# A change to a kernel

A Trainium2 kernel in raw Bass. Each change is traced through the code before it is run; then its result is given, and at the end why.

## The inputs

The reference program's inputs, by name, type and shape:

~~~text
L0_attn_hidden_states: float32 [8, 512, 128]
L0_attn_W_in: float32 [128, 256]
L0_attn_W_xproj: float32 [128, 40]
L0_attn_W_dt: float32 [8, 128]
L0_attn_b_dt: float32 [128]
L0_attn_A_log: float32 [128, 16]
L0_attn_D: float32 [128]
L0_attn_W_out: float32 [256, 128]
L0_attn_K_x: float32 [128, 1, 4]
L0_attn_b_x: float32 [128]
L0_attn_K_z: float32 [128, 1, 4]
L0_attn_b_z: float32 [128]
L0_ffn_router_w: float32 [16, 128]
L0_ffn_bias: float32 [16]
L0_ffn_gate_w: float32 [16, 128, 128]
L0_ffn_up_w: float32 [16, 128, 128]
L0_ffn_down_w: float32 [16, 128, 128]
L0_ffn_sh_gate_w: float32 [128, 256]
L0_ffn_sh_up_w: float32 [128, 256]
L0_ffn_sh_down_w: float32 [256, 128]
~~~

## The kernel

This version passes the check below. Parts that the changes do not touch are left out, as marked.

~~~python
import numpy as np
import concourse.bass as bass
from concourse import mybir
from collections import namedtuple
from contextlib import ExitStack
FP32 = mybir.dt.float32
F32R = mybir.dt.float32r
ALU = mybir.AluOpType
ACT = mybir.ActivationFunctionType
AX = mybir.AxisListType
P = 128
# ... lines 12 to 17 stand in the diff
GROUPS, TOP_EXPERTS, TOP_GROUPS = 4, 4, 2
EPG = E // GROUPS
ROUTE_SCALE = 2.5
NS, RANK, TAPS = 16, 8, 4
EPS = 1e-5
LAG = 4
ACTS = 3
C_SLOTS = 8
PARTS = 2
PAIRS = NS // 2
ALL_PAIRS = BATCH * PAIRS
RING = 4
# ... lines 30 to 33 left out
def need(eng, sem, n):
    if n > 0:
        eng.wait_ge(sem, n)
class Steps:
    def __init__(self, eng, sem, base):
        self.eng, self.sem, self.base, self.n = eng, sem, base, 0
    def do(self, ins):
        ins.then_inc(self.sem, 1)
        self.n += 1
    def settle(self):
        need(self.eng, self.sem, self.base + self.n)
def program(nc, x_in, w_in, w_xproj, w_dt, b_dt, a_log, d_skip, w_out, k_x, b_x, k_z, b_z,
            router_w, route_bias, gate_w, up_w, down_w, sh_gate_w, sh_up_w, sh_down_w, out):
    ctx = ExitStack()
    with ctx:
        def sb(name, shape, dt=FP32):
            return ctx.enter_context(nc.sbuf_tensor(name, shape, dt))
        x_sb = sb("x_sb", [P, BATCH, TT, D])
        ident = sb("ident", [P, P])
# ... lines 53 to 62 left out
        bank = [ctx.enter_context(nc.psum_tensor(f"bank{n}", [P, 2, SEQ], FP32)) for n in range(4)]
        router_sb = sb("router_sb", [P, E])
        bias_sb = sb("bias_sb", [P, E])
        sel_n_row = sb("sel_n_row", [P, NS])
        before = sb("before", [P, GROUPS, GROUPS])
        same_tile = sb("same_tile", [P, 2 * TT, E])
        xt = sb("xt", [P, 2, SEQ])
        x_parts = sb("x_parts", [P, 2, 2, SEQ], F32R)
        x_hi, x_lo = x_parts[:, :, 0], x_parts[:, :, 1]
        sg = sb("sg", [P, 2, SEQ])
        act = sb("act", [P, ACTS, SEQ])
        with nc.sbuf_tensor("states", [P, 2, 2, SEQ], FP32) as states:
            pass
        act_hi = sb("act_hi", [P, LAG, SEQ], F32R)
        with nc.sbuf_tensor("z_third", [P, SEQ], FP32) as z_third:
# ... lines 78 to 84 stand in the diff
        th = sb("th", [P, 2 * TT, E])
        score = sb("score", [P, 2 * TT, E])
        biased = sb("biased", [P, 2 * TT, E])
        pair_sum = sb("pair_sum", [P, 2 * TT * GROUPS, 6])
        g_score = sb("g_score", [P, 2 * TT, GROUPS])
        g_ge = sb("g_ge", [P, 2 * TT, GROUPS, GROUPS])
        g_gt = sb("g_gt", [P, 2 * TT, GROUPS, GROUPS])
        g_rank = sb("g_rank", [P, 2 * TT * GROUPS])
        g_in = sb("g_in", [P, 2 * TT * GROUPS])
        masked = sb("masked", [P, 2 * TT, E])
        top8 = sb("top8", [P, 2 * TT, 8])
        above = sb("above", [P, 2 * TT, E])
        tied = sb("tied", [P, 2 * TT, E])
        n_above = sb("n_above", [P, 2 * TT])
# ... lines 99 to 105 stand in the diff
        w_bc = sb("w_bc", [P, 2, 2 * NS])
        w_xp_t = sb("w_xp_t", [RANK, P])
        w_dt_sb = sb("w_dt_sb", [RANK, P])
        w_delta = sb("w_delta", [P, P])
        w_out_sb = sb("w_out_sb", [P, 2, D])
        b_x_sb = sb("b_x_sb", [P, 1])
        b_z_sb = sb("b_z_sb", [P, 1])
        b_dt_sb = sb("b_dt_sb", [P, 1])
        d_sb = sb("d_sb", [P, 1])
        a_log_sb = sb("a_log_sb", [P, NS])
        a_neg = sb("a_neg", [P, NS])
        log_consts = sb("log_consts", [P, 2 * len(LOG1P)])
        sel_n = sb("sel_n", [P, NS], F32R)
        x_pad = sb("x_pad", [P, SEQ + TAPS - 1])
        u = sb("u", [P, 3, SEQ])
        z = sb("z", [P, 2, SEQ])
        delta = sb("delta", [P, 2, SEQ])
        du = sb("du", [P, 2, SEQ])
        bc_parts = sb("bc_parts", [P, 2, SEQ], F32R)
        y_sb = sb("y_sb", [P, SEQ])
# ... lines 126 to 129 left out
        f1 = Ffn(nc, ctx, shared, 0, setup, norm, c_dram[0], None)
        mamba = Mamba(nc, ctx, shared, setup, norm, c2_dram, f1)
        f2 = Ffn(nc, ctx, shared, 1, setup, norm, c_dram[1], out)
        f1.after, f2.mamba = mamba, mamba
        with nc.Block() as block:
            @block.sync
            def _(sp):
                setup.load(sp)
                f1.load_weights_of_rows(sp)
                mamba.load_c(sp)
                f2.load_weights_of_rows(sp)
            @block.gpsimd
            def _(pool):
# ... lines 143 to 145 left out
                head = mamba.pool_head(pool)
# ... lines 147 to 152 left out
                for g, _ in enumerate(mamba.pool_pairs(pool)):
# ... lines 154 to 158 left out
            def _(ae):
                f1.act_front(ae)
                head = mamba.act_head(ae)
# ... lines 162 to 171 left out
                for g, _ in enumerate(mamba.act_pairs(ae)):
                    if g in FRONT_ACT:
# ... lines 174 to 180 left out
            def _(dve):
                setup.dve_consts(dve)
                f1.dve_front(dve)
                head = mamba.dve_head(dve)
# ... lines 185 to 190 left out
                for g, _ in enumerate(mamba.dve_pairs(dve)):
                    if g == 1:
                        f1.dve_last(dve, mamba.y_acc)
# ... lines 194 to 197 left out
                tail = mamba.dve_tail(dve)
# ... lines 199 to 203 left out
            def _(pe):
                f1.pe_front(pe)
                head = mamba.pe_head(pe)
# ... lines 207 to 211 left out
                mamba.pe_between(pe)
                front = f2.pe_front_pieces(pe)
                for g, _ in enumerate(mamba.pe_pairs(pe)):
                    if g in FRONT_PE:
                        next(front)
                tail = mamba.pe_tail(pe)
# ... lines 218 to 220 left out
                        next(tail)
                        next(tail)
                    if g == 1:
                        next(tail)
                f2.pe_last(pe)
HEAD_DVE = (101, 102, 104, 126, 127, 129, 134, 135, 136, 137)
HEAD_POOL = (102, 127, 129)
HEAD_ACT = (105, 106, 109, 113, 117, 120, 124, 125, 128, 131, 132, 133, 135, 137)
# ... lines 229 to 236 stand in the diff
    def __init__(self, nc, ctx, m):
        self.nc, self.m = nc, m
        def sem(name):
            return ctx.enter_context(nc.semaphore(name))
        self.x_loaded = [sem("x_first"), sem("x_second"), sem("x_rest")]
        self.router_loaded, self.bias_loaded, self.small_loaded = (
            sem("router_loaded"), sem("bias_loaded"), sem("small_loaded"))
        self.experts_loaded = [sem(f"experts_loaded{n}") for n in range(len(self.CHUNKS))]
# ... lines 245 to 250 left out
    def load(self, sp):
        m = self.m
        x_sb, stage, x_in = m["x_sb"], m["stage"], m["x_in"]
        def load_x(a, b, done):
            sp.dma_start(x_sb[:, a:b], x_in[a:b].rearrange("b (t p) d -> p b t d", p=P)).then_inc(done, 16)
        load_x(0, 1, self.x_loaded[0])
        sp.dma_start(m["router_sb"][:, :], m["router_w"]).then_inc(self.router_loaded, 16)
        for n, ((a, b), done) in enumerate(zip(self.CHUNKS, self.experts_loaded)):
# ... lines 259 to 264 left out
            for part, src in enumerate(srcs):
                sp.dma_start(stage[:, a:b, part, :], src).then_inc(done, 16)
            if n == 0:
                load_x(1, 2, self.x_loaded[1])
                sp.dma_start(m["bias_sb"][:, :], m["route_bias"].partition_broadcast(P)
# ... lines 270 to 279 left out
        for dst, src in small:
            sp.dma_start(dst, src).then_inc(self.small_loaded, 16)
# ... lines 282 to 286 left out
    def pool_first(self, pool):
        nc, m = self.nc, self.m
        nc.gpsimd.memset(m["ident"][:], 0.0).then_inc(self.idents, 1)
# ... lines 290 to 293 left out
        nc.gpsimd.affine_select(out=m["ident"][:], in_=m["ident"][:], compare_op=ALU.not_equal, fill=1.0, base=0,
# ... lines 295 to 300 left out
        for part in range(PARTS):
            steps.settle()
            steps.do(nc.gpsimd.affine_select(out=row[:], in_=row[:], compare_op=ALU.not_equal, fill=1.0,
                                             base=-part * 2 * NS, pattern=[[-1, NS]], channel_multiplier=1))
        assert steps.n == self.SELECTS
        for v in (m["x_pad"][:, 0:1], m["x_pad"][:, SEQ + 1:SEQ + TAPS - 1], m["bc_parts"][:].bitcast(FP32)):
# ... lines 307 to 322 left out
    def act_high_parts(self, ae, n):
        a, b = self.CHUNKS[n]
        ae.wait_ge(self.experts_loaded[n], 48)
        self.nc.scalar.activation(self.m["w_hi"][:, a:b], self.m["stage"][:, a:b], ACT.Copy
                                  ).then_inc(self.hi_done, 1)
    def act_selector(self, ae):
        m = self.m
        ae.wait_ge(self.selects, self.SELECTS)
        self.nc.scalar.activation(m["sel_n"][:], m["sel_n_row"][:], ACT.Copy).then_inc(self.selector_done, 1)
    def pool_taps(self, pool, n):
        m = self.m
        h, k = divmod(n, TAPS)
        self.wait_small(pool)
        self.nc.gpsimd.tensor_tensor(m["w_tap"][:, h, k, :], m["w_in_sb"][:, h, :], m["taps_row"][:, h, :, k],
                                     ALU.mult).then_inc(self.taps_done, 1)
    def dve_consts(self, dve):
# ... lines 339 to 344 stand in the diff
            zero.do(nc.vector.memset(m["log_consts"][:, 2 * n:2 * n + 1], a))
            zero.do(nc.vector.memset(m["log_consts"][:, 2 * n + 1:2 * n + 2], b))
        zero.settle()
        zero.do(nc.vector.memset(m["same_tile"][:, :, 0:1], 0.0))
        zero.settle()
    def pe_delta_weight(self, pe, step, f1):
        nc, m = self.nc, self.m
        if step == 0:
            self.wait_small(pe)
            f1.onto_misc(pe, self.xp_act, 1)
            nc.tensor.transpose(f1.misc[0:RANK, 0:P], m["w_xp"][:, 0:RANK], m["ident"][:, :]).then_inc(self.xp_pe, 1)
        else:
            f1.onto_misc(pe, self.xp_act, 2)
            nc.tensor.matmul(f1.misc[:, 0:P], m["w_xp_t"][:, :], m["w_dt_sb"][:, :], start=True,
                             stop=True).then_inc(self.xp_pe, 1)
    def act_delta_weight(self, ae, step, misc):
        nc, m = self.nc, self.m
        ae.wait_ge(self.xp_pe, step + 1)
        dst, src = (m["w_xp_t"][:, :], misc[0:RANK, 0:P]) if step == 0 else (m["w_delta"][:, :], misc[:, 0:P])
        nc.scalar.activation(dst, src, ACT.Copy).then_inc(self.xp_act, 1)
# ... lines 365 to 370 left out
class Norm:
    ROW_STEPS = 2 * TT
    def __init__(self, nc, ctx, m):
        self.nc, self.m = nc, m
        def sem(name):
            return ctx.enter_context(nc.semaphore(f"norm_{name}"))
        self.step, self.mv_ready, self.var_ready, self.rstd_ready = (
            sem("step"), sem("mv_ready"), sem("var_ready"), sem("rstd_ready"))
        self.shift_ready, self.xn_ready, self.xt_ready = sem("shift_ready"), sem("xn_ready"), sem("xt_ready")
    def dve_stats(self, dve, r):
        nc, m = self.nc, self.m
        q, steps = r % 2, Steps(dve, self.step, r * TT)
        for t in range(TT):
            steps.do(nc.vector.bn_stats(m["stats"][:, q, t, :], m["x_sb"][:, r % BATCH, t, :]))
    def dve_aggregate(self, dve, r):
        nc, m = self.nc, self.m
        dve.wait_ge(self.step, (r + 1) * TT)
        for t in range(TT):
            last = nc.vector.bn_aggr(m["mean_var"][:, r % 2, t, :], m["stats"][:, r % 2, t, :])
        last.then_inc(self.mv_ready, 1)
    def pool_root(self, pool, r, rows):
        nc, m = self.nc, self.m
        q = slice(r % 2, r % 2 + rows)
        pool.wait_ge(self.mv_ready, r + rows)
        need(pool, self.xn_ready, r - 2 + rows)
        nc.gpsimd.tensor_scalar(m["var_eps"][:, q, :], m["mean_var"][:, q, :, 1], EPS, None, ALU.add
                                ).then_inc(self.var_ready, rows)
        pool.wait_ge(self.var_ready, r + rows)
        nc.gpsimd.tensor_tensor(m["rstd"][:, q, :], m["var_eps"][:, q, :], m["minus_half"][:, q, :], ALU.pow
                                ).then_inc(self.rstd_ready, rows)
    def dve_shift(self, dve, r, rows):
        nc, m = self.nc, self.m
        q = slice(r % 2, r % 2 + rows)
        dve.wait_ge(self.rstd_ready, r + rows)
        nc.vector.scalar_tensor_tensor(m["shift"][:, q, :], m["mean_var"][:, q, :, 0], -1.0, m["rstd"][:, q, :],
                                       ALU.mult, ALU.mult).then_inc(self.shift_ready, rows)
    def act_apply(self, ae, r):
# ... lines 408 to 410 left out
        need(ae, self.xt_ready, r - 1)
        for t in range(TT):
            last = nc.scalar.activation(m["xn"][:, q, t, :], m["x_sb"][:, r % BATCH, t, :], ACT.Identity,
                                        scale=m["rstd"][:, q, t:t + 1], bias=m["shift"][:, q, t:t + 1])
        last.then_inc(self.xn_ready, 1)
    def pe_transpose(self, pe, r, dst):
        nc, m = self.nc, self.m
        pe.wait_ge(self.xn_ready, r + 1)
# ... lines 419 to 429 stand in the diff
        self.c_dram, self.out, self.first = c_dram, out, p * 2 * BATCH
        bank = m["bank"]
        self.h_bank, self.u_bank, self.s_bank = bank[0], bank[1], bank[2]
        self.acc, self.misc = bank[3][:, 0, :], bank[3][:, 1, :]
        self.misc_reader = None
        self.mamba = self.after = None
        def sem(name):
            return ctx.enter_context(nc.semaphore(f"f{p + 1}_{name}"))
        self.h_ready, self.u_ready, self.sg_ready, self.w_done = (
            sem("h_ready"), sem("u_ready"), sem("sg_ready"), sem("w_done"))
        self.act_ready, self.hi_ready, self.lo_ready, self.down_done = (
            sem("act_ready"), sem("hi_ready"), sem("lo_ready"), sem("down_done"))
        self.acc_read, self.ot_ready, self.x_added = sem("acc_read"), sem("ot_ready"), sem("x_added")
# ... lines 443 to 450 stand in the diff
        self.spread_ready = sem("spread_ready") if out is None else None
        self.scratch = self.s_bank[:, 1, :] if out is None else self.acc
    def route_score(self, r, rows):
        nt = rows * TT
        if r == 0:
            return self.scratch[:, 0:nt * E].rearrange("p (t e) -> p t e", t=nt)
        return self.m["score"][:, TT * (r % 2):TT * (r % 2) + nt]
    def step_of(self, g):
        for r, at in reversed(self.PAIRED[self.p].items()):
            if at <= g < at + 2 * NE:
                return r, g - at
        return None, None
    def steps_of(self, r):
        return QUICK if self.p == 0 and r == 2 else SLOW
    def rows_before(self, r):
        if self.p:
            return r // 2
        return r if r < 2 else 1 + r // 2
# ... lines 469 to 480 stand in the diff
                need(sp, self.w_done, r * E + e - C_SLOTS + 1)
                sp.dma_start(m["c_ring"][:, e % C_SLOTS, :], self.c_dram[r, e].partition_broadcast(P)
                             ).then_inc(self.c_loaded[e % C_SLOTS], 16)
                if e == 4 and r % 2 == 0 and r >= 2:
                    store_row(r + 1)
                if rows is not None and r and e == E - 4:
                    sp.wait_ge(self.x_added, r)
                    sp.dma_start(rows[r - 1], m["x_sb"][:, r - 1]).then_inc(self.stored, 16)
            if r == 0 or r % 2 and r + 1 < BATCH:
                store_row(r + 1)
        if rows is not None:
            sp.wait_ge(self.x_added, BATCH)
            sp.dma_start(rows[BATCH - 1], m["x_sb"][:, BATCH - 1]).then_inc(self.stored, 16)
            sp.wait_ge(self.stored, 16 * BATCH)
# ... lines 495 to 508 left out
    def pool_blocks(self, pool):
        m = self.m
        for i in range(BATCH):
            for k in range(NE):
                g = i * NE + k
                if self.mamba and g == 0:
                    pool.wait_ge(self.mamba.out_ready, BATCH - 2)
# ... lines 516 to 519 left out
                r, step = self.step_of(g)
                if step == 1:
# ... lines 522 to 525 left out
    def act_copy_xt(self, ae, r):
        nc, m = self.nc, self.m
        ae.wait_ge(self.norm.xt_ready, self.first + r + 1)
        need(ae, self.x_lo_ready, r - 1)
        nc.scalar.activation(m["xt"][:, r % 2], self.misc, ACT.Copy).then_inc(self.xt_copied, 1)
    def act_high_x(self, ae, r):
        nc, m = self.nc, self.m
        ae.wait_ge(self.xt_copied, r + 1)
        nc.scalar.activation(m["x_hi"][:, r % 2], m["xt"][:, r % 2], ACT.Copy).then_inc(self.x_hi_ready, 1)
    def act_scores(self, ae, r, rows):
        nc, m = self.nc, self.m
        b, tiles = self.rows_before(r), slice(TT * (r % 2), TT * (r % 2 + rows))
        flat = lambda v: v[:, tiles].rearrange("p t e -> p (t e)")
        ae.wait_ge(self.logits_ready, b + 1)
        nc.scalar.activation(flat(m["th"]), self.misc[:, 0:rows * TT * E], ACT.Tanh, scale=0.5
                             ).then_inc(self.tanh_ready, 1)
# ... lines 542 to 552 stand in the diff
        self.nc.scalar.activation(self.m["out_t"][:, :], self.acc, ACT.Copy, scale=0.5).then_inc(self.acc_read, 1)
    def act_front(self, ae):
        norm, setup = self.norm, self.setup
        self.nc.scalar.preload_act_table_set("silu_and_others")
        norm.act_apply(ae, self.first)
        self.act_copy_xt(ae, 0)
        self.act_high_x(ae, 0)
        setup.act_high_parts(ae, 0)
# ... lines 561 to 563 left out
    def act_front_pieces(self, ae):
        norm = self.norm
        norm.act_apply(ae, self.first)
        yield
        norm.act_apply(ae, self.first + 1)
        yield
        self.act_copy_xt(ae, 0)
        yield
        self.act_copy_xt(ae, 1)
        yield
# ... lines 574 to 583 stand in the diff
        if self.p:
            nc.scalar.preload_act_table_set("silu_and_others")
        for i in range(BATCH):
            for k in range(NE):
                g = i * NE + k
                ae.wait_ge(self.h_ready, g + 1)
                if k < NSH or self.p == 0 and g < NSH + 2:
                    need(ae, self.act_ready, g - 1)
                    nc.scalar.activation(m["sg"][:, g % 2], self.h_bank[:, g % 2], ACT.Silu
                                         ).then_inc(self.sg_ready, 1)
                else:
                    if self.mamba and g == NSH:
                        ae.wait_ge(self.mamba.y_ready, BATCH)
                    if self.mamba and g == NSH + 1:
                        ae.wait_ge(self.mamba.x_added, BATCH)
                    need(ae, self.w_done, i * E + k - NSH - 1)
                    if self.p == 0 and g == 5:
# ... lines 601 to 608 stand in the diff
                    if self.mamba and j in (0, 2):
                        ae.wait_ge(self.mamba.sum_done, ALL_PAIRS - RING + 1 + j // 2)
                    nc.scalar.activation(m["act_hi"][:, j % LAG], m["act"][:, j % ACTS], ACT.Copy
                                         ).then_inc(self.hi_ready, 1)
                if i and k == LAG - 1:
                    self.act_read_acc(ae, i - 1)
                if self.p == 0 and g == 1:
# ... lines 616 to 623 stand in the diff
                    norm.act_apply(ae, self.first + r + at.apply.index(step))
                if step in at.copy:
# ... lines 626 to 633 stand in the diff
    def act_last(self, ae):
        self.act_read_acc(ae, BATCH - 1)
    def dve_route(self, dve, r, rows):
        nc, m = self.nc, self.m
        b, nt = self.rows_before(r), rows * TT
        tiles = slice(TT * (r % 2), TT * (r % 2) + nt)
        s = Steps(dve, self.route_step, self.FIRST_STEPS + (b - 1) * self.ROUTE_STEPS if b else 0)
        (biased, pair_sum, g_score, g_ge, g_gt, masked, top8, above, tied, n_above, tie_at, picked, total) = (
# ... lines 642 to 648 stand in the diff
            biased_too = masked = part(1)
            g_ge = part(2).rearrange("p t (g h) -> p t g h", g=GROUPS)
            tied = part(2)
            g_rank, total_too = rest(GROUPS), self.scratch[:, 2 * nt * E:2 * nt * E + nt]
            g_score_too, n_above, weighted = rest(GROUPS).rearrange("p (t g) -> p t g", t=nt), rest(1), part(3)
        else:
            biased_too, g_score_too, weighted, total_too = biased, g_score, picked, total
        flat = lambda a: a.rearrange("p t e -> p (t e)")
# ... lines 657 to 659 left out
        s.do(nc.vector.tensor_tensor(biased, score, m["bias_sb"][:].unsqueeze(1).broadcast_to([P, nt, E]), ALU.add))
        s.settle()
        if r == 0:
            s.do(nc.vector.tensor_tensor(biased_too, score, m["bias_sb"][:].unsqueeze(1).broadcast_to([P, nt, E]),
                                         ALU.add))
            s.settle()
        b4, b4_too, at = grouped(biased), grouped(biased_too), 0
        for gap in range(1, EPG):
            n = EPG - gap
            s.do(nc.vector.tensor_tensor(pair_sum[:, :, at:at + n], b4[:, :, 0:n], b4_too[:, :, gap:EPG], ALU.add))
            at += n
# ... lines 671 to 676 left out
        other = g_score.unsqueeze(2).broadcast_to([P, nt, GROUPS, GROUPS])
        own = g_score_too.unsqueeze(3).broadcast_to([P, nt, GROUPS, GROUPS])
# ... lines 679 to 682 left out
        s.do(nc.vector.tensor_tensor(g_ge, g_ge, m["before"][:].unsqueeze(1).broadcast_to([P, nt, GROUPS, GROUPS]),
# ... lines 684 to 693 left out
        g_in_e = g_in.unsqueeze(2).broadcast_to([P, nt * GROUPS, EPG])
# ... lines 695 to 699 left out
        for t in range(nt):
            last = nc.vector.max(top8[:, t, :], masked[:, t, :])
            if t == TT - 1 and nt > TT:
                yield
        s.do(last)
        yield
        s.settle()
        fourth = top8[:, :, TOP_EXPERTS - 1:TOP_EXPERTS].broadcast_to([P, nt, E])
# ... lines 708 to 716 left out
        s.do(nc.vector.tensor_tensor(tie_at, tie_at, n_above.unsqueeze(2).broadcast_to([P, nt, E]), ALU.add))
# ... lines 718 to 723 left out
        s.settle()
        s.do(nc.vector.tensor_tensor(weighted, picked, score, ALU.mult))
        yield
        s.settle()
        s.do(nc.vector.tensor_reduce(total_too, weighted, AX.X, ALU.add))
        s.settle()
        s.do(nc.vector.tensor_scalar(total_too, total_too, 1e-20, None, ALU.add))
        yield
# ... lines 732 to 741 stand in the diff
        for r in range(2):
            setup.wait_row(dve, r)
            norm.dve_stats(dve, r)
            norm.dve_aggregate(dve, r)
            norm.dve_shift(dve, r, 1)
        setup.dve_low_part(dve, 0)
        dve.wait_ge(setup.bias_loaded, 16)
        dve.wait_ge(setup.idents, 4)
# ... lines 750 to 767 left out
    def dve_blocks(self, dve):
        nc, m, norm = self.nc, self.m, self.norm
        routing = self.dve_route(dve, 1, 1) if self.p == 0 else None
        for i in range(BATCH):
            for k in range(NE):
                g, e = i * NE + k, k - NSH
                dve.wait_ge(self.sg_ready, g + 1)
                if k >= NSH:
                    w = i * E + e
                    silu, weight = self.s_bank[:, g % 2], m["c_ring"][:, e % C_SLOTS, :]
                    if self.p == 0 and w < 2:
                        silu, weight = m["sg"][:, g % 2], (self.misc, self.acc)[w]
                        dve.wait_ge(self.spread_ready, w + 1)
# ... lines 781 to 783 left out
                    need(dve, self.act_ready, g - 1)
                    nc.vector.tensor_tensor(m["sg"][:, g % 2], silu, weight,
                                            ALU.mult).then_inc(self.w_done, 1)
                dve.wait_ge(self.u_ready, g + 1)
                if k >= NSH:
                    dve.wait_ge(self.w_done, w + 1)
                need(dve, self.lo_ready, g - ACTS + 1)
                nc.vector.tensor_tensor(m["act"][:, g % ACTS], m["sg"][:, g % 2], self.u_bank[:, g % 2],
                                        ALU.mult).then_inc(self.act_ready, 1)
                r, step = self.step_of(g)
                if i and k == 6:
# ... lines 795 to 801 stand in the diff
                if step in (0, 1):
                    norm.dve_stats(dve, self.first + r + step)
                if step in (1, 2):
                    norm.dve_aggregate(dve, self.first + r + step - 1)
                if step == 4:
                    norm.dve_shift(dve, self.first + r, 2)
                if step is not None:
                    route = self.steps_of(r).route
                    if step == min(route):
                        routing = self.dve_route(dve, r, 2)
                    for _ in range(route.get(step, 0)):
                        next(routing, None)
                yield
    def onto_misc(self, pe, sem, n):
        if self.misc_reader:
            pe.wait_ge(*self.misc_reader)
        self.misc_reader = sem, n
    def pe_transpose_xn(self, pe, r):
        self.onto_misc(pe, self.xt_copied, r + 1)
        self.norm.pe_transpose(pe, self.first + r, self.misc)
    def pe_logits(self, pe, r, rows):
        nc, m = self.nc, self.m
        self.onto_misc(pe, self.tanh_ready, self.rows_before(r) + 1)
        pe.wait_ge(self.xt_copied, r + rows)
        for n in range(rows * TT):
            q, t = (r + n // TT) % 2, n % TT
# ... lines 828 to 847 stand in the diff
        pe.wait_ge(self.lo_ready, j + 1)
        if k == 0:
            need(pe, self.acc_read, i)
            if self.p == 0 and i == 0:
                pe.wait_ge(self.w_done, 2)
            if self.mamba and i == 0:
                pe.wait_ge(self.mamba.rows_copied, 2 * BATCH)
        hi, lo = m["w_hi"][:, k, 2, :], m["w_lo"][:, k, 2, :]
        first, last = k == 0, k == NE - 1
        nc.tensor.matmul(self.acc, hi, m["act_hi"][:, j % LAG], start=first, stop=False, skip_group_check=True)
        nc.tensor.matmul(self.acc, lo, m["act_hi"][:, j % LAG], start=False, stop=False, skip_group_check=True)
        nc.tensor.matmul(self.acc, hi, m["act_lo"][:, j % LAG], start=False, stop=last,
                         skip_group_check=True).then_inc(self.down_done, 1)
    def pe_transpose_out(self, pe, i, dst):
        nc, m = self.nc, self.m
        pe.wait_ge(self.acc_read, i + 1)
        for t in range(TT):
            last = nc.tensor.transpose(dst[:, t * P:(t + 1) * P], m["out_t"][:, t * P:(t + 1) * P], m["ident"][:, :])
        last.then_inc(self.ot_ready, 1)
    def pe_product(self, pe, dst, n, g):
# ... lines 868 to 872 left out
        nc.tensor.matmul(dst, m["w_hi"][:, k, n, :], x_hi, start=True, stop=False)
        nc.tensor.matmul(dst, m["w_lo"][:, k, n, :], x_hi, start=False, stop=False)
        if k == 0:
            pe.wait_ge(self.x_lo_ready, i + 1)
        return nc.tensor.matmul(dst, m["w_hi"][:, k, n, :], x_lo, start=False, stop=True)
    def pe_front(self, pe):
        pe.wait_ge(self.setup.idents, 4)
        self.pe_transpose_xn(pe, 0)
        pe.wait_ge(self.setup.router_loaded, 16)
        self.pe_logits(pe, 0, 1)
    def pe_front_pieces(self, pe):
        mamba = self.mamba
        pe.wait_ge(mamba.soft_act, mamba.SQUARES + (BATCH - 2) * mamba.ACT_SOFT + 2)
        self.pe_transpose_xn(pe, 0)
        yield
# ... lines 888 to 895 stand in the diff
            for k in range(NE):
                g = i * NE + k
                if self.p == 0 and i == 0:
                    self.setup.pe_wait_parts(pe, k)
                if self.mamba and g == 0:
                    pe.wait_ge(self.mamba.scan_done, ALL_PAIRS - 1)
                need(pe, self.sg_ready, g - 1)
                self.pe_product(pe, self.h_bank[:, g % 2], 0, g).then_inc(self.h_ready, 1)
                if i and k < LAG:
                    self.pe_down(pe, g - LAG)
                if self.mamba and g == 0:
                    pe.wait_ge(self.mamba.scan_done, ALL_PAIRS)
                need(pe, self.act_ready, g - 1)
                self.pe_product(pe, self.u_bank[:, g % 2], 1, g).then_inc(self.u_ready, 1)
                if k >= LAG:
                    self.pe_down(pe, g - LAG)
# ... lines 912 to 924 stand in the diff
                r, step = self.step_of(g)
                at = self.steps_of(r)
                if step in at.turn:
# ... lines 928 to 935 stand in the diff
            self.pe_down(pe, j)
        self.onto_misc(pe, self.x_added, BATCH)
        self.pe_transpose_out(pe, BATCH - 1, self.misc)
class Mamba:
    ACT_SOFT, POOL_SOFT = 11, 5
    SQUARES = 7
    SOFT_PIECES = (0, 0, 0, 2, 2, 2, 0, 0)
    def __init__(self, nc, ctx, m, setup, norm, c_dram, f1):
        self.nc, self.m, self.setup, self.norm, self.c_dram, self.f1 = nc, m, setup, norm, c_dram, f1
        bank = m["bank"]
        self.b_bank = bank[0], bank[1]
        self.y_acc, self.misc = bank[2][:, 0, :], bank[2][:, 1, :]
        self.front = bank[3]
        room = m["stage"][:].rearrange("p a b c -> p (a b c)")
        size = 2 * SEQ
        self.decay = room[:, 0:RING * size].rearrange("p (a s l) -> p a s l", a=RING, s=2)
        self.staged = room[:, RING * size:(RING + 2) * size].rearrange("p (a s l) -> p a s l", a=2, s=2)
        assert (RING + 2) * size + SEQ <= NE * 3 * P
        sg, act = m["sg"], m["act"]
        last = room[:, (RING + 2) * size:(RING + 2) * size + SEQ]
# ... lines 956 to 962 stand in the diff
        self.xt_copied, self.conv_x, self.conv_z = sem("xt_copied"), sem("conv_x"), sem("conv_z")
        self.u_gated, self.z_gated, self.raw_copied = sem("u_gated"), sem("z_gated"), sem("raw_copied")
        self.bc_ready, self.dt_ready = sem("bc_ready"), sem("dt_ready")
        self.rows_copied, self.parts_ready, self.c_stored = sem("rows_copied"), sem("parts_ready"), sem("c_stored")
        self.c_loaded = [sem(f"c_loaded{n}") for n in range(RING)]
        self.soft_act, self.soft_mul, self.du_ready = sem("soft_act"), sem("soft_mul"), sem("du_ready")
        self.b_ready, self.decay_ready, self.zeroed = sem("b_ready"), sem("decay_ready"), sem("zeroed")
        self.in_done, self.scan_done, self.mul_done, self.sum_done = (
# ... lines 971 to 977 left out
    def load_c(self, sp):
        m = self.m
        for i in range(BATCH):
            sp.wait_ge(self.rows_copied, 2 * (i + 1))
            sp.dma_start(self.c_dram[i], self.bc_rows[NS:2 * NS, :]).then_inc(self.c_stored, 16)
            sp.wait_ge(self.c_stored, 16 * (i + 1))
            for n in range(PAIRS):
                g = i * PAIRS + n
                if g < RING:
                    sp.wait_ge(self.f1.w_done, BATCH * E - C_SLOTS + 2 * g + 2)
                need(sp, self.mul_done, g - RING + 1)
                slot = m["c_ring"][:, 2 * (n % RING):2 * (n % RING) + 2, :]
                sp.dma_start(slot.rearrange("p s l -> p (s l)"),
                             self.c_dram[i, 2 * n:2 * n + 2].rearrange("s l -> (s l)").partition_broadcast(P)
                             ).then_inc(self.c_loaded[n % RING], 16)
    def pool_low_rows(self, pool, r):
        pool.wait_ge(self.rows_copied, 2 * (r + 1))
        low = self.m["bc_parts"][0:2 * NS, r % 2, :]
        self.nc.gpsimd.tensor_tensor(low, self.bc_rows[0:2 * NS, :], low.bitcast(FP32),
                                     ALU.subtract).then_inc(self.parts_ready, 1)
# ... lines 998 to 1038 left out
    def act_copy_xt(self, ae, r, src):
        ae.wait_ge(self.norm.xt_ready, BATCH + r + 1)
        need(ae, self.conv_z, r)
        self.nc.scalar.activation(self.m["x_pad"][:, 1:SEQ + 1], src, ACT.Copy).then_inc(self.xt_copied, 1)
    def act_raw(self, ae, r, h, src):
        ae.wait_ge(self.conv_z if h else self.conv_x, r + 1)
        dst = self.z_rows[r] if h else self.m["u"][:, r]
        self.nc.scalar.activation(dst, src, ACT.Copy).then_inc(self.raw_copied, 1)
# ... lines 1047 to 1056 left out
        if r == 2:
            ae.wait_ge(self.raw_copied, 4)
            for z in self.z_rows[0:2]:
                nc.scalar.activation(z, z, ACT.Gelu, bias=m["b_z_sb"][:, 0:1]).then_inc(self.z_gated, 1)
        ae.wait_ge(self.conv_z, r + 1)
        nc.scalar.activation(self.z_rows[r % 3], self.front[:, 1, :], ACT.Gelu, bias=m["b_z_sb"][:, 0:1]
                             ).then_inc(self.z_gated, 1)
        nc.scalar.preload_act_table_set("exp_and_others")
# ... lines 1065 to 1072 stand in the diff
                             ).then_inc(self.rows_copied, 1)
        nc.scalar.activation(self.bc_rows[0:4 * NS, :], src[0:4 * NS, :], ACT.Copy).then_inc(self.rows_copied, 1)
    def act_soft(self, ae, r, src, then=None):
        nc, m = self.nc, self.m
        absolute, relu, e, factors = self.soft_bufs if r else self.first_bufs
        s = Steps(ae, self.soft_act, self.SQUARES + (r - 1) * self.ACT_SOFT if r else 0)
        ae.wait_ge(self.dt_ready, r + 1)
        need(ae, self.du_ready, r)
        s.do(nc.scalar.activation(absolute, src, ACT.Abs, bias=m["b_dt_sb"][:, 0:1]))
        s.do(nc.scalar.activation(relu, src, ACT.Relu, bias=m["b_dt_sb"][:, 0:1]))
# ... lines 1083 to 1085 left out
        s.do(nc.scalar.activation(e, absolute, ACT.Exp, scale=-1.0))
# ... lines 1087 to 1103 left out
    def act_decays(self, ae, g):
        nc, m = self.nc, self.m
        i, n = divmod(g, PAIRS)
        need(ae, self.scan_done, g - RING + 1)
# ... lines 1108 to 1111 left out
        for s in range(2):
            nc.scalar.activation(self.decay[:, g % RING, s, 1:SEQ], m["delta"][:, i % 2, 1:SEQ], ACT.Exp,
                                 scale=m["a_neg"][:, 2 * n + s:2 * n + s + 1]).then_inc(self.decay_ready, 1)
    def act_head(self, ae):
        misc = self.f1.misc
# ... lines 1117 to 1205 left out
    def dve_input(self, dve, g):
# ... lines 1207 to 1212 left out
        nc.vector.tensor_tensor(b, m["du"][:, i % 2].unsqueeze(1).broadcast_to([P, 2, SEQ]), b,
                                ALU.mult).then_inc(self.in_done, 1)
    def dve_skip_term(self, dve, i):
        m = self.m
        dve.wait_ge(self.sum_done, (i + 1) * PAIRS)
        need(dve, self.out_ready, i)
# ... lines 1219 to 1225 left out
    def dve_pairs(self, dve):
# ... lines 1227 to 1230 left out
        for i in range(BATCH):
            for n in range(PAIRS):
# ... lines 1233 to 1235 left out
                need(dve, self.sum_done, g - RING + 1)
# ... lines 1237 to 1258 left out
    def pe_conv(self, pe, r, h, taps, dst):
        nc, m = self.nc, self.m
        pe.wait_ge(self.xt_copied, r + 1)
        for k in taps:
            last = nc.tensor.matmul(dst, m["w_tap"][:, h, k, :], m["x_pad"][:, k:k + SEQ],
                                    start=(k == 0), stop=(k == TAPS - 1))
        if TAPS - 1 in taps:
            last.then_inc(self.conv_z if h else self.conv_x, 1)
    def pe_bc(self, pe, r, dst):
        m = self.m
        pe.wait_ge(self.u_gated, r + 1)
        self.nc.tensor.matmul(dst[0:4 * NS, :], m["w_bc"][:].rearrange("p a b -> p (a b)"), m["u"][:, r % 3],
                              start=True, stop=True).then_inc(self.bc_ready, 1)
    def pe_delta(self, pe, r, dst):
        m = self.m
        self.nc.tensor.matmul(dst, m["w_delta"][:, :], m["u"][:, r % 3], start=True,
                              stop=True).then_inc(self.dt_ready, 1)
    def pe_spread(self, pe, g):
        m = self.m
        i, n = divmod(g, PAIRS)
        need(pe, self.scan_done, g - 1)
        if n == 0:
            pe.wait_ge(self.parts_ready, i + 1)
        for s in range(2):
            last = self.nc.tensor.matmul(self.b_bank[g % 2][:, s, :], m["sel_n"][:, 2 * n + s:2 * n + s + 1].broadcast_to([P, P]),
                                         m["bc_parts"][:, i % 2, :], start=True, stop=True)
        last.then_inc(self.b_ready, 1)
    def pe_add_states(self, pe, g):
# ... lines 1287 to 1289 left out
        if n == 0:
            need(pe, self.y_ready, i)
        pe.wait_ge(self.mul_done, g + 1)
        for s in range(2):
            last = self.nc.tensor.matmul(self.y_acc, self.m["ident"][:, :], self.state(g).rearrange(
                "p s l -> p s l")[:, s, :], start=(n == 0 and s == 0), stop=(n == PAIRS - 1 and s == 1), skip_group_check=True)
        last.then_inc(self.sum_done, 1)
    def pe_project_out(self, pe, i, tiles):
# ... lines 1298 to 1300 left out
        for t in tiles:
            cols = slice(t * P, (t + 1) * P)
            nc.tensor.matmul(self.misc[:, cols], m["y_sb"][:, cols], m["w_out_sb"][:, 0, :], start=True, stop=False)
            last = nc.tensor.matmul(self.misc[:, cols], self.z_rows[i % 3][:, cols], m["w_out_sb"][:, 1, :], start=False,
                                    stop=True)
        if TT - 1 in tiles:
            last.then_inc(self.out_ready, 1)
    def pe_first_conv(self, pe, r, h):
        self.f1.onto_misc(pe, self.raw_copied, 2 * r + h + 1)
# ... lines 1310 to 1313 left out
    def pe_head(self, pe):
        f1, misc = self.f1, self.f1.misc
        f1.onto_misc(pe, self.xt_copied, 1)
# ... lines 1317 to 1322 left out
        f1.onto_misc(pe, self.xt_copied, 2)
# ... lines 1324 to 1326 left out
        f1.onto_misc(pe, self.rows_copied, 2)
        self.pe_bc(pe, 0, misc)
        yield
        f1.onto_misc(pe, self.soft_act, 2)
# ... lines 1331 to 1333 left out
    def pe_between(self, pe):
        f1 = self.f1
# ... lines 1336 to 1343 left out
        pe.wait_ge(f1.w_done, BATCH * E)
        self.norm.pe_transpose(pe, BATCH + 2, self.misc)
        f1.pe_transpose_out(pe, BATCH - 1, self.y_acc)
    def pe_pairs(self, pe):
        front = self.front
        for i in range(BATCH):
            for n in range(PAIRS):
# ... lines 1351 to 1355 left out
                if n == 0 and i + 1 < BATCH:
# ... lines 1357 to 1360 left out
                    need(pe, self.z_gated, i + 2 if i else 0)
# ... lines 1362 to 1375 left out
                if n == 4 and i:
                    need(pe, self.xt_copied, min(i + 3, BATCH))
                    self.pe_project_out(pe, i - 1, range(TT))
                if n == 6 and i + 3 < BATCH:
                    need(pe, self.x_added, i)
# ... lines 1381 to 1394 left out
def kernel(**inputs):
# ... lines 1396 to 1410 left out
    args.append(nc.dram_tensor("out_0", (BATCH, SEQ, D), FP32, kind="ExternalOutput").ap())
# ... lines 1412 to 1414 left out
~~~

## The check

Each version is built for the chip and then run in the instruction-level simulator with its race detector on. The run must end, and the outputs must be finite and agree with the reference within bounds. A version can fail by a data race, a semaphore race, a deadlock, NaN or inf, wrong values, a read of memory that it has not written, or a refusal by the build. The simulator fills memory that was never written with NaN and refuses most reads of bytes that still belong to an earlier tile.

## Change 1, to the kernel above

~~~diff
--- before.py
+++ after.py
@@ -12,6 +12,7 @@
 D = 128
 BATCH, SEQ = 8, 512
 TT = SEQ // P
+Q = 32
 E, NSH = 16, 2
 NE = E + NSH
 BLOCKS = BATCH * NE
@@ -78,7 +79,8 @@
             pass
         act_lo = sb("act_lo", [P, LAG, SEQ], F32R)
         out_t = sb("out_t", [P, SEQ])
-        c_rows = sb("c_rows", [4 * NS, 2, SEQ])
+        c_rows = sb("c_rows", [P, 2, P])
+        bc_rows = sb("bc_rows", [4 * NS, SEQ])
         c_ring = sb("c_ring", [P, C_SLOTS, SEQ])
         c_dram = nc.dram_tensor("c_dram", (2, BATCH, E, SEQ), FP32, kind="Internal").ap()
         c2_dram = nc.dram_tensor("c2_dram", (BATCH, NS, SEQ), FP32, kind="Internal").ap()
@@ -99,7 +101,7 @@
         tie_at = sb("tie_at", [P, 2 * TT, E])
         picked = sb("picked", [P, 2 * TT, E])
         total = sb("total", [P, 2 * TT])
-        comb = sb("comb", [P, 2 * TT, E])
+        comb = sb("comb", [P, 2 * TT, Q])
         w_in_sb = sb("w_in_sb", [P, 2, P])
         w_tap = sb("w_tap", [P, 2, TAPS, P])
         w_xp = sb("w_xp", [P, RANK])
@@ -229,8 +231,8 @@
 HEAD_PE = (108, 111, 112, 115, 116, 119, 122, 123, 127, 130, 133, 134)
 FRONT_DVE = {41: 1, 43: 1, 45: 1, 54: 2, 55: 2, 56: 2, 57: 2, 58: 2, 59: 1, 60: 1, 61: 1}
 FRONT_POOL = (44, 58)
-FRONT_ACT = (46, 48, 50, 52, 54, 56, 62)
-FRONT_PE = (49, 51, 52, 61)
+FRONT_ACT = (46, 48, 50, 52, 54, 56)
+FRONT_PE = (49, 51, 52)
 class Setup:
     CHUNKS = [(0, NSH), (NSH, 6), (6, 10), (10, 14), (14, NE)]
     SELECTS = 1 + PARTS
@@ -339,6 +341,7 @@
         nc, m = self.nc, self.m
         zero = Steps(dve, self.consts, 0)
         zero.do(nc.vector.memset(m["same_tile"][:], 1.0))
+        zero.do(nc.vector.memset(m["comb"][:], 0.0))
         for n, (a, b) in enumerate(LOG1P):
             if n == len(LOG1P) - 1:
                 b *= LOG1P_SCALE
@@ -419,11 +422,12 @@
         for t in range(TT):
             last = nc.tensor.transpose(dst[:, t * P:(t + 1) * P], m["xn"][:, r % 2, t, :], m["ident"][:, :])
         last.then_inc(self.xt_ready, 1)
-Prep = namedtuple("Prep", "apply turn copy logits scores route comb_turn comb_copy")
-SLOW = Prep((6, 7), (8, 10), (9, 11), 13, 14, {15 + n: 1 for n in range(13)}, (30, 32), (31, 33))
-QUICK = Prep((5, 6), (7, 9), (8, 10), 12, 13, {14 + n: 2 for n in range(7)}, (23, 25), (24, 26))
+Prep = namedtuple("Prep", "apply turn copy logits scores route")
+SLOW = Prep((6, 7), (8, 10), (9, 11), 13, 14, {15 + n: 1 for n in range(14)})
+QUICK = Prep((5, 6), (7, 9), (8, 10), 12, 13, {14 + n: 2 for n in range(7)})
 class Ffn:
     FIRST_STEPS, ROUTE_STEPS = 27, 25
+    STORED = 16 * P // Q
     PAIRED = {2: 9, 4: 37, 6: 73}, {2: 1, 4: 37, 6: 73}
     def __init__(self, nc, ctx, m, p, setup, norm, c_dram, out):
         self.nc, self.m, self.p, self.setup, self.norm = nc, m, p, setup, norm
@@ -443,8 +447,7 @@
         self.xt_copied, self.logits_ready, self.tanh_ready, self.score_ready = (
             sem("xt_copied"), sem("logits_ready"), sem("tanh_ready"), sem("score_ready"))
         self.x_hi_ready, self.x_lo_ready = sem("x_hi_ready"), sem("x_lo_ready")
-        self.comb_ready, self.ct_ready, self.ct_copied, self.ct_stored = (
-            sem("comb_ready"), sem("ct_ready"), sem("ct_copied"), sem("ct_stored"))
+        self.comb_ready, self.ct_turned, self.ct_stored = sem("comb_ready"), sem("ct_turned"), sem("ct_stored")
         self.c_loaded = [sem(f"c_loaded{n}") for n in range(C_SLOTS)]
         self.route_step = sem("route_step")
         self.stored = sem("stored") if out is not None else None
@@ -469,12 +472,15 @@
     def load_weights_of_rows(self, sp):
         m = self.m
         rows = None if self.out is None else self.out.rearrange("b (t p) d -> b p t d", p=P)
+        c_parts = self.c_dram.rearrange("b e (t q k) -> b q e t k", t=TT, k=Q)
         def store_row(r):
-            sp.wait_ge(self.ct_copied, r + 1)
-            sp.dma_start(self.c_dram[r], m["c_rows"][0:E, r % 2, :]).then_inc(self.ct_stored, 16)
+            sp.wait_ge(self.ct_turned, r + 1)
+            for q in range(P // Q):
+                sp.dma_start(c_parts[r, q], m["c_rows"][q * Q:q * Q + E, r % 2].rearrange("e (t k) -> e t k", t=TT)
+                             ).then_inc(self.ct_stored, 16)
         store_row(0)
         for r in range(BATCH):
-            sp.wait_ge(self.ct_stored, 16 * (r + 1))
+            sp.wait_ge(self.ct_stored, self.STORED * (r + 1))
             for e in range(2 if self.p == 0 and r == 0 else 0, E):
                 if self.mamba and r == 0 and e < C_SLOTS:
                     sp.wait_ge(self.mamba.mul_done, ALL_PAIRS - RING + e // 2 + 1)
@@ -542,11 +548,6 @@
         ae.wait_ge(self.tanh_ready, b + 1)
         nc.scalar.activation(self.route_score(r, rows).rearrange("p t e -> p (t e)"), flat(m["th"]), ACT.Copy, scale=0.5, bias=0.5
                              ).then_inc(self.score_ready, 1)
-    def act_copy_ct(self, ae, r):
-        nc, m = self.nc, self.m
-        ae.wait_ge(self.ct_ready, r + 1)
-        need(ae, self.ct_stored, 16 * (r - 1))
-        nc.scalar.activation(m["c_rows"][0:E, r % 2], self.misc[0:E, :], ACT.Copy).then_inc(self.ct_copied, 1)
     def act_read_acc(self, ae, i):
         ae.wait_ge(self.down_done, (i + 1) * NE)
         need(ae, self.ot_ready, i)
@@ -574,10 +575,6 @@
         self.act_scores(ae, 0, 2)
         yield
         self.act_high_x(ae, 0)
-        yield
-        ae.wait_ge(self.mamba.c_stored, 16 * BATCH)
-        ae.wait_ge(self.mamba.parts_ready, BATCH)
-        self.act_copy_ct(ae, 0)
         yield
     def act_blocks(self, ae):
         nc, m, norm = self.nc, self.m, self.norm
@@ -601,8 +598,6 @@
                         ae.wait_ge(self.comb_ready, 1)
                     nc.scalar.activation(self.s_bank[:, g % 2], self.h_bank[:, g % 2], ACT.Silu
                                          ).then_inc(self.sg_ready, 1)
-                if self.p == 0 and g == 2:
-                    self.act_copy_ct(ae, 0)
                 for j in ([g - 2] if g > 1 else []) + ([g - 1, g] if g == BLOCKS - 1 else []):
                     ae.wait_ge(self.act_ready, j + 1)
                     need(ae, self.down_done, j - LAG + 1)
@@ -616,8 +611,6 @@
                     self.act_copy_xt(ae, 1)
                 if self.p == 0 and g == 5:
                     self.act_scores(ae, 1, 1)
-                if g == (1 if self.p else 15):
-                    self.act_copy_ct(ae, 1)
                 r, step = self.step_of(g)
                 at = self.steps_of(r)
                 if step in at.apply:
@@ -626,8 +619,6 @@
                     self.act_copy_xt(ae, r + at.copy.index(step))
                 if step == at.scores:
                     self.act_scores(ae, r, 2)
-                if step in at.comb_copy:
-                    self.act_copy_ct(ae, r + at.comb_copy.index(step))
                 if k == 6 and i + 1 < BATCH:
                     self.act_high_x(ae, i + 1)
                 yield
@@ -642,7 +633,7 @@
             m[n][:, 0:nt * m[n].shape[1] // (2 * TT)] for n in (
                 "biased pair_sum g_score g_ge g_gt masked top8 above tied n_above tie_at picked total").split())
         g_rank, g_in = m["g_rank"][:, 0:nt * GROUPS], m["g_in"][:, 0:nt * GROUPS]
-        score, comb = self.route_score(r, rows), m["comb"][:, tiles]
+        score, comb = self.route_score(r, rows), m["comb"][:, tiles, 0:E]
         if r == 0:
             part = lambda n: self.scratch[:, n * nt * E:(n + 1) * nt * E].rearrange("p (t e) -> p t e", t=nt)
             rest = lambda n: self.scratch[:, 3 * nt * E:3 * nt * E + nt * n]
@@ -732,10 +723,15 @@
         s.settle()
         s.do(nc.vector.reciprocal(total, total_too))
         s.settle()
-        need(dve, self.ct_ready, r + rows - 2)
         nc.vector.scalar_tensor_tensor(comb, weighted, ROUTE_SCALE, total.unsqueeze(2).broadcast_to([P, nt, E]),
                                        ALU.mult, ALU.mult).then_inc(self.comb_ready, 1)
         assert s.n == (self.ROUTE_STEPS if r else self.FIRST_STEPS), s.n
+        yield
+        dve.wait_ge(self.comb_ready, b + 1)
+        for n in range(r, r + rows):
+            need(dve, self.ct_stored, self.STORED * (n - 1))
+            nc.vector.transpose(m["c_rows"][:, n % 2], m["comb"][:, TT * (n % 2):TT * (n % 2 + 1)].rearrange(
+                "p t e -> p (t e)")).then_inc(self.ct_turned, 1)
         yield
     def dve_front(self, dve):
         norm, setup = self.norm, self.setup
@@ -795,7 +791,7 @@
                     self.dve_add(dve, i - 1, self.misc)
                 if self.p == 0 and 6 <= g < 14:
                     next(routing, None)
-                    if g < 10:
+                    if g < 11:
                         next(routing, None)
                 if g == 9 and self.p == 0:
                     self.setup.wait_row(dve, 2)
@@ -828,20 +824,16 @@
             last = nc.tensor.matmul(self.misc[:, n * E:(n + 1) * E], m["xt"][:, q, t * P:(t + 1) * P],
                                     m["router_sb"][:, :], start=True, stop=True)
         last.then_inc(self.logits_ready, 1)
-    def pe_transpose_comb(self, pe, r):
-        nc, m = self.nc, self.m
-        self.onto_misc(pe, self.ct_copied, r + 1)
-        pe.wait_ge(self.comb_ready, self.rows_before(r) + 1)
-        for t in range(TT):
-            last = nc.tensor.transpose(self.misc[0:E, t * P:(t + 1) * P], m["comb"][:, TT * (r % 2) + t, :],
-                                       m["ident"][:, :])
-        last.then_inc(self.ct_ready, 1)
     def pe_spread_first(self, pe):
         self.onto_misc(pe, self.w_done, 1)
-        pe.wait_ge(self.ct_copied, 1)
+        pe.wait_ge(self.ct_turned, 1)
         for e, dst in enumerate((self.misc, self.acc)):
-            self.nc.tensor.matmul(dst, self.m["ident"][0:E, e:e + 1].broadcast_to([E, P]),
-                                  self.m["c_rows"][0:E, 0, :], start=True, stop=True).then_inc(self.spread_ready, 1)
+            for q in range(P // Q):
+                last = self.nc.tensor.matmul(dst.rearrange("p (t q k) -> p q t k", t=TT, k=Q)[:, q],
+                                             self.m["ident"][:, q * Q + e:q * Q + e + 1].broadcast_to([P, P]),
+                                             self.m["c_rows"][:, 0].rearrange("e (t k) -> e t k", t=TT),
+                                             start=True, stop=True)
+            last.then_inc(self.spread_ready, 1)
     def pe_down(self, pe, j):
         nc, m = self.nc, self.m
         i, k = divmod(j, NE)
@@ -888,8 +880,6 @@
         self.pe_transpose_xn(pe, 1)
         yield
         self.pe_logits(pe, 0, 2)
-        yield
-        self.pe_transpose_comb(pe, 0)
         yield
     def pe_blocks(self, pe):
         for i in range(BATCH):
@@ -912,13 +902,9 @@
                 if self.p == 0 and g == 1:
                     self.pe_transpose_xn(pe, 1)
                 if self.p == 0 and g == 2:
-                    self.pe_transpose_comb(pe, 0)
-                if self.p == 0 and g == 3:
                     self.pe_spread_first(pe)
                 if self.p == 0 and g == 4:
                     self.pe_logits(pe, 1, 1)
-                if g == (1 if self.p else 14):
-                    self.pe_transpose_comb(pe, 1)
                 if i and k == 5:
                     self.onto_misc(pe, self.x_added, i)
                     self.pe_transpose_out(pe, i - 1, self.misc)
@@ -928,8 +914,6 @@
                     self.pe_transpose_xn(pe, r + at.turn.index(step))
                 if step == at.logits:
                     self.pe_logits(pe, r, 2)
-                if step in at.comb_turn:
-                    self.pe_transpose_comb(pe, r + at.comb_turn.index(step))
                 yield
     def pe_last(self, pe):
         for j in range(BLOCKS - LAG, BLOCKS):
@@ -956,7 +940,7 @@
         self.soft_bufs = sg[:, 0], sg[:, 1], act[:, 0], (sg[:, 0], act[:, 1], m["out_t"][:, :], last)
         s, d = self.staged, self.decay
         self.first_bufs = s[:, 0, 0], s[:, 0, 1], s[:, 1, 0], (s[:, 0, 0], s[:, 1, 1], d[:, 3, 0], d[:, 3, 1])
-        self.bc_rows = m["c_rows"][:, 0, :]
+        self.bc_rows = m["bc_rows"]
         self.z_rows = m["z"][:, 0], m["z"][:, 1], m["z_third"][:, :]
         def sem(name):
             return ctx.enter_context(nc.semaphore(f"mb_{name}"))
@@ -1065,8 +1049,6 @@
     def act_parts(self, ae, r, src):
         nc, m = self.nc, self.m
         ae.wait_ge(self.bc_ready, r + 1)
-        if r == 0:
-            ae.wait_ge(self.f1.ct_stored, 16 * BATCH)
         need(ae, self.parts_ready, r)
         need(ae, self.c_stored, 16 * r)
         nc.scalar.activation(m["bc_parts"][0:4 * NS, r % 2, :], src[0:4 * NS, :], ACT.Copy
~~~

### Trace

1. Hunks in order.
- `Q = 32` is added.
- `c_rows` becomes `[P, 2, P]`; new SBUF tensor `bc_rows [64, 512]`.
- `comb` widens to `[P, 8, 32]`.
- `FRONT_ACT` loses 62, `FRONT_PE` loses 61.
- `dve_consts` gains a memset of `comb` on `consts`.
- `Prep` loses `comb_turn` and `comb_copy`; `SLOW.route` has 14 steps; `STORED = 16 * P // Q`.
- `ct_ready` and `ct_copied` give way to `ct_turned`.
- `store_row` issues four DMAs into `c_parts[r, q]`; SP waits for `STORED * (r + 1)`.
- `act_copy_ct` and its calls go, with the waits on `mamba.c_stored` and `parts_ready`.
- `dve_route` writes `comb[:, tiles, 0:E]`, drops the `ct_ready` wait, adds a yield and `nc.vector.transpose` into `c_rows`.
- `g < 10` becomes `g < 11`.
- `pe_transpose_comb` goes; `pe_spread_first` issues eight matmuls and moves from g = 3 to g = 2.
- Mamba uses its own `bc_rows`; `act_parts` drops the `f1.ct_stored` wait.

2. Layout. The Trainium skill, "VectorE: DVE Perf Modes", states that the DVE transpose turns each 32×32 block on its own, SBUF to SBUF. Input `comb[p = 32q + k, 32t + e]` of shape [128, 128] lands at `c_rows[32q + e, 32t + k]`. The token is `t*128 + 32q + k`, which is the split `(t q k)` of `c_parts`. The source `c_rows[q*Q:q*Q+E]` as `e t k` is [16, 4, 32] and matches `c_parts[r, q]`. Columns 16 to 31 of `comb` are written only by the memset, so partitions 32q+16 to 32q+31 of `c_rows` receive zeros and all 128 partitions are defined. `16 * P // Q` evaluates as 2048 // 32 = 64, four DMAs of 16.

3. Is the memset ordered and counted? `zero.do` counts it and `zero.settle()` waits for it on DVE before `dve_front`. The `same_tile[:, :, 0:1]` memset also follows a settle. Any outside wait on `consts` with a fixed count would stand in left-out lines. Space: `c_rows` falls from 4096 to 1024 bytes, `bc_rows` adds 2048, `comb` adds 512; net -512 per partition.

4. Is the new last piece of `dve_route` reached? One more `next` is needed than before. Row 1 of f1: the old count was g = 6..13 (8) plus g = 6..9 (4), 12 calls; the new count is 13, the last at g = 13. `SLOW` goes from 13 to 14 calls, steps 15..28, so g = 52..65 for r = 4 and g = 88..101 for r = 6. `QUICK` is unchanged at 7 × 2 = 14, and a two-row route needs at most 14, the last at step 20, g = 29. A two-row route has one extra yield (`t == TT - 1 and nt > TT`), which agrees with 12 against 13 before and 13 against 14 now. For r = 0, the driver in `dve_front` (lines 750 to 767) and the use of `FRONT_DVE` are left out. `FRONT_DVE` sums to 3 + 10 + 3 = 16 and is unchanged; the printed lines do not show how many of these calls routing takes.

5. `ct_turned` counts. Increments come per row in order: 1 (front), 2 (g = 13), 3 and 4 (g = 29), 5 and 6 (g = 65), 7 and 8 (g = 101). `store_row(r)` waits for r + 1. For f2 the front route turns rows 0 and 1, and r = 2 with at = 1 turns at g = 29. All increments come from DVE.

6. Write after read on `c_rows`. Turning row n waits for `ct_stored >= 64(n - 1)`, rows 0..n-2 stored. Can a partial count from a later row meet it? SP order: store 0, wait 64, loads of row 0, store 1, wait 128, loads of row 1, store 2, wait 192, store 3 at e = 4 of row 2, store 4 after row 3. Every store is issued after the wait for the previous full total, so one row's four DMAs alone are in flight and every wait is a multiple of 64. For n = 3 the wait is 128, and store 2 (released by the turn of row 2) is issued only after SP itself passed 128. Slot 0 is also read by PE in `pe_spread_first`; DVE waits on `spread_ready` 1 and 2 at g = 2 and 3, far ahead of the turn at g = 29. Across f1 and f2: DVE consumed f1's row 7 weights through `c_loaded`, issued after SP's wait for 512, before f2's first turn.

7. Deadlock? DVE at g = 29 needs store 1, issued after the row 0 loads, which need `w_done` up to 15 - 8 + 1 = 8 (g = 9), and `ct_turned` 2 (g = 13). Row 1 loads follow, first used at g = 20. Store 2 comes after row 1's loads (`w_done` 24, g = 27) and the turn at g = 29; first use is g = 38. At g = 65 the turn of row 5 needs 256: store 3 needs `w_done` 32 + 4 - 7 = 29 (g = 32), met. In f2, DVE at g = 29 needs 128, and SP's output store at r = 1, e = 12 comes after store 1 and waits `x_added` 1 (g = 24). No cycle appears.

8. `comb` hazards. The writer and the transpose are both on DVE; `dve.wait_ge(self.comb_ready, b + 1)` covers the read after write. The next write to the same tiles comes after `score_ready` and many settled steps; the removed `ct_ready` wait guarded a PE reader that is gone. Those steps wait on later DVE instructions' completion on an in-order queue.

9. `pe_spread_first`. Stationary `ident[:, 32q+e]` broadcast to [128, 128] picks partition 32q + e; the moving operand is [128, 4, 32]; the output covers columns `t*128 + 32q + k`, 128 columns inside one bank. The Trainium skill, "PSUM — Partial Sum Buffer", states that `first_mm` clears bits and not data, so the four groups leave each other's columns intact and together cover all 512. `spread_ready` still counts 2. The strided output costs speed only.

10. Chain on `misc`. f1: transposes and logits of row 0, `pe_transpose_xn(1)` at g = 1 sets the reader `xt_copied` 2, the spread at g = 2 waits for it and for `ct_turned` 1, logits at g = 4 wait `w_done` 1. ACT copies at g = 1 without needing PE's g = 2 tail. Row 0's scores in `scratch` stay guarded by `comb_ready` at g = 5. In f2 `scratch` is `acc`; `pe_down` at g = 4 follows `act_ready`, issued by DVE after the front route. `misc` and `acc` are separate banks.

11. Removed waits. The `c_stored`, `parts_ready` and `f1.ct_stored` waits protected the shared `c_rows`; `bc_rows` is now separate, written by `act_parts` before its reads, with `need(ae, self.parts_ready, r)` and `need(ae, self.c_stored, 16 * r)` kept. `act_front_pieces` and `pe_front_pieces` each lose one piece, matching the shorter tuples.

12. Forecast. No printed line shows a fault. The riskiest new access is the DVE transpose into `c_rows[:, n % 2]` against the stores, closed by `need(dve, self.ct_stored, self.STORED * (n - 1))`. The open point is the unseen driver of f2's front route. A pass is expected.

Verdict before the run: it passes the check (chance of passing: 70 in 100).

### Result

The version passed the check.

## Why change 1 passed

A near version deadlocked:

~~~text
DeadlockException: Deadlock detected!
simulate(): machine quiescent with 24 timeline(s) still parked — deadlock:
  core 0 I-114: parked on SemWait { wait: SyncWait { sync_type: semaphore, id: 152, ant_name: Some("f1_ct_turned"), wait_mode: sem_ge_imm, wait_value: Some(2), wait_reg: None }, receive_overhead_ns: 0 }
  core 0 I-2069: parked on SemWait { wait: SyncWait { sync_type: semaphore, id: 137, ant_name: Some("f1_w_done"), wait_mode: sem_ge_imm, wait_value: Some(17), wait_reg: None }, receive_overhead_ns: 8 }
[cut]
~~~

From that version to this one:

~~~diff
--- before.py
+++ after.py
@@ -792,5 +792,5 @@
                 if self.p == 0 and 6 <= g < 14:
                     next(routing, None)
-                    if g < 10:
+                    if g < 11:
                         next(routing, None)
                 if g == 9 and self.p == 0:
~~~

The tightest spot is the number of `next(routing, None)` calls for row 1 of f1. The change appends a `yield` and a new last piece to `dve_route`, and that piece holds the increment of `ct_turned`. The rule comes from the code: a generator piece is emitted only if a `next` reaches it. The passing kernel's route had no such piece, so `g < 10` served there.

With `g < 10` the calls are 8 (g = 6..13) plus 4, 12 in all. With `g < 11` they are 8 plus 5, 13, and the last emits the transpose at g = 13.

In the near version row 1 is never turned, and `routing` is rebound at g = 23 for r = 2. The message fits: I-114 waits for `f1_ct_turned` 2, the wait in `store_row(1)`. SP therefore never loads row 1's weights. DVE needs the first at g = 20 (its `c_loaded` wait is likely in left-out lines), before the next turn at g = 29. `w_done` stops at 16; I-2069 waits for 17, likely ACT's `need(ae, self.w_done, i * E + k - NSH - 1)` at g = 22, which gives 16 + 4 - 2 - 1 = 17. The message does not name the engine, and DVE's `dve.wait_ge(self.w_done, w + 1)` at g = 20 also asks for 17.

The pass says nothing of the chip (not run).

The trace in hindsight. The forecast was right. Step 4 decided it: 12 calls became 13, the count whose absence deadlocked the near version.

Step 4 rested on an inference: the total of yields was taken from the passing counts, since parts of `dve_route` are left out. It left open the drivers for r = 0, and the pass settles for the simulator that both f1's and f2's front routes reach the transpose. Step 3's doubt about an outside wait on `consts` is settled the same way. Step 6 relied on the unprinted `c_loaded` wait, and step 11 on the unprinted body under `if g in FRONT_ACT:`; the loop over `FRONT_PE` is printed, and its three calls match the three pieces left.

To carry over. When a piece is appended to a generator that emits instructions, recount the `next` calls at every driver, since a call too few leaves the last piece unemitted and raises no error; then check that the semaphore raised in the last piece reaches each waited value.
